# A change to a kernel

A Trainium2 kernel in raw Bass for eight cores. Each change is traced through the code before it is run; then its result is given, and at the end why.

## The inputs

From the reference program:

~~~python
kernel_name = 'mk_sandwich_d2_jaxref_1024_851b07'
~~~

The reference program's inputs, by name, type and shape, before any split over the cores:

~~~text
L0_attn_x: float32 [16, 2048, 1024]
L0_attn_wq_w: float32 [1024, 1024]
L0_attn_wq_b: float32 [1024]
L0_attn_wk_w: float32 [1024, 1024]
L0_attn_wk_b: float32 [1024]
L0_attn_wv_w: float32 [1024, 1024]
L0_attn_wv_b: float32 [1024]
L0_attn_wo_w: float32 [1024, 1024]
L0_attn_wo_b: float32 [1024]
L0_ffn_W_r: float32 [1024, 1024]
L0_ffn_W_k: float32 [1024, 1024]
L0_ffn_W_v: float32 [1024, 1024]
L0_ffn_mu_r: float32 [1024]
L0_ffn_mu_k: float32 [1024]
L1_attn_Wqkv: float32 [3072, 1024]
L1_attn_Wout: float32 [1024, 1024]
L1_ffn_w_gate: int32 [3072, 1024]
L1_ffn_w_up: int32 [3072, 1024]
L1_ffn_w_down: int32 [1024, 3072]
~~~

## The kernel

This version passes the check below. Parts that the changes do not touch are left out, as marked.

~~~python
import numpy as np
import ml_dtypes
from contextlib import ExitStack
import concourse.bass as bass
import concourse.mybir as mybir
from concourse.bass_utils import run_bass_kernel_spmd
F32 = mybir.dt.float32
BF16 = mybir.dt.bfloat16
I32 = mybir.dt.int32
ALU = mybir.AluOpType
AF = mybir.ActivationFunctionType
AX = mybir.AxisListType.X
NCORES = 8
D = 1024
# ... lines 15 to 17 left out
NSTRIPE = TOK // STRIPE
TPS = 4
NCH = D // 128
H = 16
DH = 64
BS = 256
HID = 3072
# ... lines 25 to 30 left out
class Map:
    def __init__(self, nc, offset, end):
        self.nc, self.at, self.end = nc, offset, end
    def __call__(self, name, shape, dtype):
        size = shape[1] * (4 if dtype == F32 else 2)
        t = self.nc.alloc_sbuf_tensor_at(name, shape, dtype, offset=self.at)
        self.at += -(-size // 32) * 32
        assert self.at <= self.end, (name, self.at, self.end)
        return t[:]
# ... lines 40 to 49 left out
        self.s_xn, self.s_tp, self.s_T = new("xn"), new("x_transposed"), new("xnT")
# ... lines 51 to 75 left out
    def wait_ended(self, e, me, k):
        for name in ("pe", "act", "dve", "pool", "sp"):
            if name != me:
                e.wait_ge(self.s_end[name], k)
    def leave(self, e, me):
        e.drain().then_inc(self.s_end[me], 1)
class Ring:
# ... lines 83 to 85 left out
        self.at = {key: i for i, key in enumerate(self.order)}
        self.read = []
    def bank(self, key):
        return self.banks[self.at[key] % len(self.banks)]
    def take(self, e, key, sem, value):
        i, nb = len(self.read), len(self.banks)
        assert self.order[i] == key, (self.order[i], key)
        if i >= nb:
            e.wait_ge(*self.read[i - nb])
        self.read.append((sem, value))
        return self.banks[i % nb]
class Flow:
    def __init__(self, nc, stack, tag, st, cd, x_in, x_out, k, eps_out=EPS):
        self.tag, self.cd, self.k, self.st = tag, cd, k, st
        self.x_in, self.x_out, self.eps_out = x_in, x_out, eps_out
        self.N0 = 4 * NSTRIPE * k
        self.ident = st.ident
        self.sems = Sems(nc, stack, tag)
        self.s_T, self.s_lno, self.s_ap = st.s_T, st.s_lno, st.s_ap
        self.nbo, self.rso = st.nbo, st.rso
        self.next = None
# ... lines 107 to 115 left out
        st, g = self.st, self.N0 + n
# ... lines 117 to 122 left out
    def dve_stats_in(self, e, n):
        st, g = self.st, self.N0 + n
        q, x = g % 4, st.xbuf(g)
        loaded, count = st.xsem(g)
        e.wait_ge(loaded, count)
        for hh in range(2):
            e.bn_stats(st.sti[:, q * 12 + hh * 6:q * 12 + hh * 6 + 6],
                       x[:, hh * 512:hh * 512 + 512])
        if g >= 4:
            e.wait_ge(st.s_lni, g - 3)
        e.drain()
        e.bn_aggr(st.mvi[:, 2 * q:2 * q + 2],
                  st.sti[:, q * 12:q * 12 + 12]).then_inc(st.s_mvi, 1)
    def pool_params(self, e, mv, rs, nb, q, eps):
        st = self.st
        e.tensor_scalar(st.ve, mv[:, 2 * q + 1:2 * q + 2], eps, None,
                        ALU.add).then_inc(st.s_pp, 1)
# ... lines 140 to 147 left out
        st, g = self.st, self.N0 + n
# ... lines 149 to 152 left out
    def act_xn(self, e, n):
        st, g = self.st, self.N0 + n
        q = g % 4
        e.wait_ge(st.s_lni, g + 1)
        if g >= 4:
            e.wait_ge(st.s_tp, g - 3)
        e.activation(st.xn[g % st.NXN], st.xbuf(g), AF.Identity,
                     bias=st.nbi[:, q:q + 1],
                     scale=st.rsi[:, q:q + 1]).then_inc(st.s_xn, 1)
# ... lines 162 to 172 left out
        st, g = self.st, self.N0 + n
        e.wait_ge(st.s_xn, g + 1)
        self.pe_tr(e, bank, st.xn[g % st.NXN]).then_inc(st.s_tp, 1)
    def act_xT(self, e, n, bank):
        st, g = self.st, self.N0 + n
# ... lines 178 to 180 left out
        e.activation(self.x_cols(n),
                     bank.bitcast(BF16).rearrange("p (c w) -> p c w", c=NCH),
                     AF.Copy).then_inc(st.s_T, 1)
    def sp_x_again(self, e, n):
        st, g = self.st, self.N0 + n
# ... lines 186 to 195 left out
        st, g = self.st, self.N0 + n
# ... lines 197 to 203 left out
        st, g = self.st, self.N0 + n
# ... lines 205 to 207 left out
    def dve_add(self, e, n, halves):
        st, g = self.st, self.N0 + n
# ... lines 210 to 214 left out
        for half in range(2):
            h = xt[:, half * 512:half * 512 + 512]
            e.scalar_tensor_tensor(h, halves[half], st.rso[:, q:q + 1], h,
                                   ALU.mult, ALU.add).then_inc(st.s_ap, 1)
    def act_norm(self, e, n):
# ... lines 220 to 222 left out
        e.activation(o, o, AF.Identity, bias=self.nbo[:, q:q + 1],
                     scale=self.rso[:, q:q + 1]).then_inc(self.s_nrm, 1)
    def dve_final(self, e, n):
        st, g = self.st, self.N0 + n
# ... lines 227 to 229 left out
        e.tensor_tensor(xt, xt, self.outb[n % 2], ALU.add).then_inc(st.s_ap, 2)
    def pool_store(self, e, n):
        st, g = self.st, self.N0 + n
# ... lines 233 to 235 left out
    def dve_norm_out(self, e, n):
        g, o = self.N0 + n, self.outb[n % 2]
        q = g % 4
        e.wait_ge(self.s_lno, g + 1)
        e.tensor_scalar(o, o, self.rso[:, q:q + 1], self.nbo[:, q:q + 1],
                        ALU.mult, ALU.add).then_inc(self.s_nrm, 1)
    def pool_final(self, e, n):
        st, g = self.st, self.N0 + n
# ... lines 244 to 246 left out
        e.tensor_tensor(xt, xt, self.outb[n % 2], ALU.add).then_inc(st.s_ap, 2)
# ... lines 248 to 250 left out
    def pool_load(e, sbuf, dram, cols, sem):
        e.dma_start(sbuf, dram.rearrange("(c p) h -> p c h", p=128)[:, :, cols]
                    ).then_inc(sem, 16)
class L0Attn(Flow):
    def __init__(self, nc, stack, sb, ps, st, cd, x_in, x_out, k):
        P = "p1"
# ... lines 257 to 266 left out
        self.xnT = sb(P + "_xnT", [128, NCH * 512], BF16)
# ... lines 268 to 278 left out
        n = self.sems.new
# ... lines 280 to 284 left out
        self.s_smm, self.s_msk = n("scores"), n("masked")
# ... lines 286 to 289 left out
        self.ring = Ring(self.pj, self.order())
# ... lines 291 to 326 left out
    def sp(self, e):
        cd = self.cd
        for t in range(TPS):
            self.sp_x(e, t)
        e.dma_start(self.bk, cd["l0a_bk"]).then_inc(self.s_b[0], 16)
        e.dma_start(self.bq, cd["l0a_bq"]).then_inc(self.s_b[1], 16)
        e.dma_start(self.mask4, cd["l0mask4"]).then_inc(self.s_b[2], 16)
# ... lines 334 to 351 left out
    def pool(self, e):
# ... lines 353 to 359 left out
        e.dma_start(self.bvb, self.cd["l0a_bvb"]).then_inc(self.s_bb[0], 16)
        self.pool_weight(e, 6)
        self.pool_weight(e, 7)
        e.dma_start(self.bob, self.cd["l0a_bob"]).then_inc(self.s_bb[1], 16)
# ... lines 364 to 383 left out
    def pe_feat(self, e, kind, s, co, w, sem, rel):
        bank = self.ring.take(e, (kind, s, co), rel, 8 * s + co + 1)
# ... lines 386 to 389 left out
        ins.then_inc(sem, 1)
# ... lines 391 to 394 left out
        bank = self.ring.take(e, ("kT", n), self.s_ktm, n + 1)
# ... lines 396 to 402 left out
        bank = self.ring.take(e, ("v", s, k), self.s_vf, 8 * s + k + 1)
# ... lines 404 to 408 left out
    def pe_scores(self, e, n):
# ... lines 410 to 413 left out
        for half in range(2):
            banks = [self.ring.take(e, ("s", n, q), self.s_msk, 4 * n + q + 1)
                     for q in (2 * half, 2 * half + 1)]
            for p in range(4 * half, 4 * half + 4):
                for hi in range(2):
# ... lines 419 to 424 left out
                    if p % 4 == 3:
                        ins.then_inc(self.s_smm, 1)
# ... lines 427 to 485 left out
    def pe(self, e):
        for t in range(TPS):
            self.pe_x(e, t)
        for s in range(NSTRIPE):
            n = 4 * s
            e.wait_ge(self.s_T, self.N0 + n + 4)
# ... lines 492 to 595 left out
    def dve_v(self, e, s, k):
# ... lines 597 to 600 left out
        e.tensor_tensor(self.vst[:, t * D + eh * 512:t * D + eh * 512 + 512],
                        self.ring.bank(("v", s, k)),
                        self.bvb[:, eh * 512:eh * 512 + 512],
                        ALU.add).then_inc(self.s_vf, 1)
    def dve_mask(self, e, n):
        for q in range(4):
            e.wait_ge(self.s_smm, 4 * n + q + 1)
            if n == 0 and q == 0:
                e.wait_ge(self.s_b[2], 16)
            e.tensor_tensor(self.sT[n % 2][:, q * 512:(q + 1) * 512],
                            self.ring.bank(("s", n, q)),
                            self.mask4, ALU.mult).then_inc(self.s_msk, 1)
    def dve_w(self, e, n):
# ... lines 614 to 617 left out
        for eh in range(2):
            h = slice(eh * 512, eh * 512 + 512)
            e.wait_ge(self.s_wmm, 2 * n + eh + 1)
            e.tensor_tensor(o[:, h], self.ring.bank(("w", n, eh)),
                            self.bob[:, h], ALU.add).then_inc(self.s_wf, 1)
# ... lines 623 to 626 left out
    def pe_psum_read(self, e):
        e.wait_ge(self.s_wf, 8 * NSTRIPE)
        e.wait_ge(self.s_T, self.N0 + 4 * NSTRIPE + 4)
# ... lines 630 to 660 left out
class L0Ffn(Flow):
    W, OFF = 528, 16
    def __init__(self, nc, stack, sb, ps, st, cd, x_in, x_out, k):
        P = "p2"
# ... lines 665 to 670 left out
        self.xnT = [sb(P + f"_xnT{i}", [128, NCH * self.W], BF16) for i in range(2)]
# ... lines 672 to 679 left out
        n = self.sems.new
        self.ring = Ring(self.pj, self.order())
# ... lines 682 to 719 left out
    def sp(self, e):
        self.st.wait_ended(e, "sp", self.k)
        e.dma_start(self.mur, self.cd["l0f_mur"]).then_inc(self.s_mu[0], 16)
        e.dma_start(self.muk, self.cd["l0f_muk"]).then_inc(self.s_mu[1], 16)
# ... lines 724 to 778 left out
    def pe_psum_read(self, e):
        e.wait_ge(self.s_T, self.N0 + 4 * NSTRIPE + 4)
# ... lines 781 to 799 left out
        bank = self.ring.take(e, ("k", s, co), self.s_krel, 8 * s + co + 1)
# ... lines 801 to 869 left out
    def act(self, e):
        self.st.wait_ended(e, "act", self.k)
        for s in range(NSTRIPE):
# ... lines 873 to 895 left out
            for t in range(1, TPS):
# ... lines 897 to 908 left out
                if more and t == 1:
                    self.act_xn(e, n + 11)
# ... lines 911 to 916 left out
    def dve_carry(self, e, u):
# ... lines 918 to 925 left out
        else:
            e.wait_ge(self.s_T, self.N0 + 4 * u)
# ... lines 928 to 930 left out
    def dve_d(self, e, u, c0, c1):
        if c0 == 0:
            e.wait_ge(self.s_T, self.N0 + 4 * u + 4)
# ... lines 934 to 937 left out
        e.tensor_tensor(
            self.dT.rearrange("p (c w) -> p c w", c=NCH)[:, c0:c1, :],
            x[:, c0:c1, self.OFF:self.OFF + 512],
            x[:, c0:c1, self.OFF - 1:self.OFF + 511],
            ALU.subtract).then_inc(self.s_d, c1 - c0)
    def dve_mix_r(self, e, u, c0, c1):
        x = self.x3(u)
        e.wait_ge(self.s_d, 8 * u + c1)
        if u >= 2:
            e.wait_ge(self.s_rmm, 8 * (u - 1))
        for c in range(c0, c1):
            e.scalar_tensor_tensor(
# ... lines 950 to 952 left out
                ALU.mult, ALU.add).then_inc(self.s_xr, 1)
    def dve_mix_k(self, e, u, c0, c1):
# ... lines 955 to 957 left out
        for c in range(c0, c1):
            e.scalar_tensor_tensor(
# ... lines 960 to 962 left out
                ALU.mult, ALU.add).then_inc(self.s_xk, 1)
    def dve_out(self, e, n):
        s, t = n // 4, n % 4
        o = self.outb[n % 2]
        if n >= 2:
            e.wait_ge(self.s_ap, 2 * (self.N0 + n) - 2)
        for eh in range(2):
            h = slice(eh * 512, eh * 512 + 512)
            e.wait_ge(self.s_vmm, 2 * n + eh + 1)
            e.wait_ge(self.s_rs, 2 * n + eh + 1)
            e.tensor_tensor(o[:, h], self.ring.bank(("v", n, eh)),
                            self.rsig[n % 2][:, h], ALU.mult).then_inc(self.s_out, 1)
# ... lines 975 to 978 left out
    def dve(self, e):
# ... lines 980 to 984 left out
        self.dve_stats_in(e, 4)
        e.wait_ge(self.s_mu[1], 16)
        self.dve_mix_k(e, 0, 0, NCH)
        self.dve_stats_in(e, 5)
        self.dve_carry(e, 1)
        self.dve_stats_in(e, 6)
        self.dve_stats_in(e, 7)
        for s in range(NSTRIPE):
            nxt, more, n = s + 1 < NSTRIPE, s + 2 <= NSTRIPE, 4 * s
            if more:
                self.dve_stats_in(e, n + 8)
# ... lines 996 to 998 left out
            if more:
                self.dve_stats_in(e, n + 9)
# ... lines 1001 to 1004 left out
            if more:
                self.dve_stats_in(e, n + 10)
                self.dve_stats_in(e, n + 11)
# ... lines 1008 to 1011 left out
class L1Attn(Flow):
    def __init__(self, nc, stack, sb, ps, st, cd, x_in, x_out, k):
# ... lines 1014 to 1020 stand in the diff
        super().__init__(nc, stack, P, st, cd, x_in, x_out, k)
# ... lines 1022 to 1029 stand in the diff
        self.otm = [sb(P + f"_otm{i}", [128, 2 * D], BF16) for i in range(2)]
        self.ofm = [sb(P + f"_ofm{i}", [128, D], BF16) for i in range(2)]
        self.outb = [sb(P + f"_out{i}", [128, D], F32) for i in range(2)]
# ... lines 1033 to 1038 left out
        n = self.sems.new
# ... lines 1040 to 1042 left out
        self.s_mm, self.s_ev = n("dense_mm"), n("dense_evicted")
        self.s_sw = [n("swapped0"), n("swapped1")]
        self.s_rot = n("rotated")
        self.s_smm, self.s_max, self.s_exp = n("scores"), n("max"), n("exp")
# ... lines 1047 to 1052 stand in the diff
    def dense_start(s):
        return 0 if s < 0 else 24 if s == 0 else 52 + 32 * (s - 1)
# ... lines 1055 to 1058 left out
    def g_v(self, u, t, eh):
        k = 2 * t + eh
        if u == 0:
            return 16 + k
        return self.dense_start(u - 1) + 16 + (4 if u >= 2 else 0) + k + (
            4 if k >= 4 else 0)
# ... lines 1065 to 1075 left out
    def order(self):
        for co in range(NCH):
            yield "d", self.g_q(0, co)
        for co in range(NCH):
            yield "d", self.g_k(0, co)
            if co % 2 == 1:
                yield "x", 4 + co // 2
        for k in range(8):
            yield "d", self.g_v(0, k // 2, k % 2)
        for s in range(NSTRIPE):
# ... lines 1086 to 1093 stand in the diff
    @staticmethod
    def slot_tr(s, j):
        if j in (5, 7, 9, 13) and s + 2 <= NSTRIPE:
            return [("x", 4 * s + 8 + (5, 7, 9, 13).index(j))]
        if j in (2, 3) and s >= 1:
            return [("o", s - 1, j)]
# ... lines 1100 to 1105 stand in the diff
        if j in (12, 13):
            return [self.g_w(s, j - 12, eh) for eh in range(2)]
# ... lines 1108 to 1114 left out
        return [self.g_v(s + 1, t, eh) for eh in range(2)]
    def own_cols(self, n):
        t = n % 4
        return self.xnT[(n // 4) % 2].rearrange("p (c w) -> p c w", c=NCH)[
            :, :, t * 128:t * 128 + 128]
    def act_wait_xnT(self, e, u):
        if u >= 2:
            e.wait_ge(self.s_mm, self.g_v(u - 2, 3, 1) + 1)
    def sp_swap(self, e, u, r):
# ... lines 1124 to 1126 left out
        if i >= 2:
            e.wait_ge(self.s_rot, i - 1)
# ... lines 1129 to 1132 left out
    def sp(self, e):
        self.st.wait_ended(e, "sp", self.k)
        e.dma_start(self.cmask, self.cd["l1cmask"]).then_inc(self.s_tab[2], 16)
# ... lines 1136 to 1163 left out
    def pool_weight(self, e, i):
        w, d, j = ((self.wqkv, "l1a_wqkvT", i) if i < 6 else
                   (self.wout, "l1a_woutT", i - 6))
        cols = slice(j * 512, j * 512 + 512)
        self.pool_load(e, w.rearrange("p (c h) -> p c h", c=NCH)[:, :, cols],
                       self.cd[d], cols, self.s_w[i])
    def pool_tables(self, e):
        e.dma_start(self.cosT, self.cd["l1cos"]).then_inc(self.s_tab[0], 16)
        e.dma_start(self.ssT, self.cd["l1sin"]).then_inc(self.s_tab[1], 16)
# ... lines 1173 to 1175 left out
    def pool(self, e):
        for n in range(4, 8):
            self.pool_params_in(e, n)
        self.st.wait_ended(e, "pool", self.k)
        self.pool_weight(e, 6)
# ... lines 1181 to 1186 stand in the diff
                self.pool_params_in(e, n)
            if s >= 1:
# ... lines 1189 to 1192 left out
            if s >= 1:
                self.pool_params_out(e, 4 * s - 2)
                self.pool_params_out(e, 4 * s - 1)
                self.pool_out(e, 4 * s - 2)
# ... lines 1197 to 1209 stand in the diff
    def pe_bank(self, e, g):
        return self.ring.take(e, ("d", g), self.s_ev, g + 1)
    def pe_x(self, e, n):
        self.pe_xT(e, n, self.ring.take(e, ("x", n), self.s_T, self.N0 + n + 1))
    def pe_o(self, e, s, t):
        b = t // 2
        bank = self.ring.take(e, ("o", s, t), self.s_ofm, 4 * s + t + 1)
# ... lines 1217 to 1219 left out
    def pe_qk(self, e, u, co, woff, g):
        if u == 0 and co % 4 == 0:
            e.wait_ge(self.s_w[(woff + co * 128) // 512], 16)
        bank = self.pe_bank(e, g)
        for c in range(NCH):
            o = c * self.W3 + woff + co * 128
            ins = e.matmul(bank, self.wqkv[:, o:o + 128],
                           self.xnT[u % 2][:, c * 512:(c + 1) * 512],
                           start=(c == 0), stop=(c == NCH - 1))
        ins.then_inc(self.s_mm, 1)
    def pe_v(self, e, u, t, eh):
        if u == 0 and t == 0:
            e.wait_ge(self.s_w[4 + eh], 16)
        bank = self.pe_bank(e, self.g_v(u, t, eh))
        for c in range(NCH):
            o = c * self.W3 + 2 * D + eh * 512
            ins = e.matmul(bank,
                           self.xnT[u % 2][:, c * 512 + t * 128:c * 512 + t * 128 + 128],
                           self.wqkv[:, o:o + 512],
                           start=(c == 0), stop=(c == NCH - 1))
        ins.then_inc(self.s_mm, 1)
    def pe_w(self, e, s, t, eh):
# ... lines 1242 to 1245 left out
        bank = self.pe_bank(e, self.g_w(s, t, eh))
        for c in range(NCH):
            ins = e.matmul(bank, self.ofm[t % 2][:, c * 128:(c + 1) * 128],
                           self.wout[:, c * D + eh * 512:c * D + eh * 512 + 512],
                           start=(c == 0), stop=(c == NCH - 1))
        ins.then_inc(self.s_mm, 1)
    def pe_scores(self, e, i):
        s, j = i // 16, i % 16
        b, p = j // 8, j % 8
        if j == 0:
            e.wait_ge(self.s_rot, 4 * s + 4)
# ... lines 1257 to 1261 left out
        for hi in range(2):
            r = slice(64 * hi, 64 * hi + 64)
            q, k = self.qrot[s % 2][r, :], self.krot[s % 2][r, :]
# ... lines 1265 to 1267 left out
        for hi in range(2):
            r = slice(64 * hi, 64 * hi + 64)
            q, k = self.qrot[s % 2][r, :], self.krot[s % 2][r, :]
# ... lines 1271 to 1273 left out
        for hi in range(2):
            for c0 in (0, 256):
                ins = e.matmul(
                    self.psc[:, hi * 512 + c0:hi * 512 + c0 + 128], self.ident,
                    self.cmask, start=False, stop=(c0 == 256))
        ins.then_inc(self.s_smm, 1)
# ... lines 1280 to 1288 left out
    def pe_values(self, e, i):
# ... lines 1290 to 1292 left out
        if p == 0:
            e.wait_ge(self.s_ev, self.g_v(s, 2 * b + 1, 1) + 1)
# ... lines 1295 to 1299 left out
        for hi in range(2):
# ... lines 1301 to 1306 left out
            out = self.po[:, 130 + hi * 65:130 + hi * 65 + 65]
            e.matmul(out, pt[:, o + 128:o + 256], v[0], start=True, stop=False)
# ... lines 1309 to 1315 stand in the diff
    def pe(self, e):
        self.prev.pe_psum_read(e)
        e.wait_ge(self.s_T, self.N0 + 4)
# ... lines 1319 to 1327 left out
        for s in range(NSTRIPE):
            nxt = s + 1 < NSTRIPE
            for j in range(16):
# ... lines 1331 to 1341 left out
                if j < 4 and nxt:
                    if j == 0:
                        e.wait_ge(self.s_T, self.N0 + 4 * s + 8)
# ... lines 1345 to 1356 left out
                    for eh in range(2):
                        self.pe_w(e, s, j - 12, eh)
# ... lines 1359 to 1370 stand in the diff
    def act_raw(self, e, u, r, co, g):
        i = 4 * u + r
        e.wait_ge(self.s_mm, g + 1)
        if i >= 2 and co % 4 == 0:
            e.wait_ge(self.s_rot, i - 1)
        e.activation(self.raw[i % 2][:, (co % 4) * 512:(co % 4) * 512 + 512],
                     self.ring.bank(("d", g)), AF.Copy,
                     scale=DH ** -0.5 if r < 2 else 1.0).then_inc(self.s_ev, 1)
    def act_v(self, e, u, t, eh):
        g = self.g_v(u, t, eh)
        e.wait_ge(self.s_mm, g + 1)
        if u >= 2 and eh == 0:
            e.wait_ge(self.s_omm, 16 * (u - 1))
        e.activation(
            self.v1[u % 2].rearrange("p (t h c) -> p t h c", t=TPS, h=H)
            [:, t, 8 * eh:8 * eh + 8, 0:64],
            self.ring.bank(("d", g)).rearrange("p (h c) -> p h c", c=64),
            AF.Copy).then_inc(self.s_ev, 1)
    def act_w(self, e, s, t, eh):
        g, n = self.g_w(s, t, eh), 4 * s + t
        e.wait_ge(self.s_mm, g + 1)
        if n >= 2 and eh == 0:
            e.wait_ge(self.s_ap, 2 * (self.N0 + n) - 2)
        e.activation(self.outb[n % 2][:, eh * 512:eh * 512 + 512],
                     self.ring.bank(("d", g)), AF.Copy).then_inc(self.s_ev, 1)
# ... lines 1396 to 1400 left out
    def act_exp(self, e, i):
# ... lines 1402 to 1405 left out
        for hi in range(2):
            for qt, (c0, c1) in enumerate(((0, 128), (128, 384))):
                ins = e.activation(
                    self.prob[i % 2][:, hi * 384 + c0:hi * 384 + c1],
# ... lines 1410 to 1415 stand in the diff
            self.act_raw(e, 0, co // 4, co, self.g_q(0, co))
            if co % 2 == 1:
                self.act_xn(e, 4 + co // 2)
        for co in range(NCH):
            self.act_raw(e, 0, 2 + co // 4, co, self.g_k(0, co))
            if co % 2 == 1:
                self.act_xT(e, 4 + co // 2, self.ring.bank(("x", 4 + co // 2)))
# ... lines 1423 to 1425 left out
        for s in range(NSTRIPE):
            nxt = s + 1 < NSTRIPE
            for j in range(16):
# ... lines 1429 to 1432 left out
                if j in (3, 5, 7, 12) and s + 2 <= NSTRIPE:
                    self.act_xn(e, 4 * s + 8 + (3, 5, 7, 12).index(j))
                for key in self.slot_tr(s, j):
                    if key[0] == "x":
                        self.act_xT(e, key[1], self.ring.bank(key))
# ... lines 1438 to 1450 left out
                    for eh in range(2):
                        self.act_w(e, s, j - 12, eh)
# ... lines 1453 to 1459 stand in the diff
    def rope_parts(self, u, r):
        i, off = 4 * u + r, (u % (NSTRIPE // 2)) * 512
        dst = (self.qrot if r < 2 else self.krot)[u % 2][
# ... lines 1463 to 1468 left out
        return i, dst, raw, swp, cos, sin
    def dve_rope_cos(self, e, u, r):
        i, dst, raw, swp, cos, sin = self.rope_parts(u, r)
# ... lines 1472 to 1476 left out
        if u >= 2:
            e.wait_ge(self.s_smm, 16 * (u - 1))
        e.tensor_tensor(dst, raw, cos, ALU.mult)
    def dve_rope_sin(self, e, u, r):
        i, dst, raw, swp, cos, sin = self.rope_parts(u, r)
        e.wait_ge(self.s_sw[i % 2], 64 * (i // 2 + 1))
        e.tensor_tensor(swp, swp, sin, ALU.mult)
        e.drain()
        e.tensor_tensor(dst, dst, swp, ALU.add).then_inc(self.s_rot, 1)
    def dve_max(self, e, i):
        e.wait_ge(self.s_smm, i + 1)
# ... lines 1488 to 1495 left out
    def dve_norm(self, e, i):
# ... lines 1497 to 1506 left out
        e.tensor_tensor(
# ... lines 1508 to 1510 left out
            ALU.mult).then_inc(self.s_on, 1)
    def dve_ofm(self, e, s, t):
        e.wait_ge(self.s_otp, 4 * s + t + 1)
        if t >= 2:
            e.wait_ge(self.s_mm, self.g_w(s, t - 2, 1) + 1)
        elif s >= 1:
            e.wait_ge(self.s_mm, self.g_w(s - 1, t + 2, 1) + 1)
        e.tensor_copy(self.ofm[t % 2],
                      self.ring.bank(("o", s, t)).bitcast(BF16)).then_inc(
                          self.s_ofm, 1)
    def dve_stats(self, e, n):
        s, t = n // 4, n % 4
        for eh in range(2):
# ... lines 1524 to 1529 stand in the diff
        self.st.wait_ended(e, "dve", self.k)
        for i in range(2):
# ... lines 1532 to 1537 left out
        for s in range(NSTRIPE):
            nxt, more, prv = s + 1 < NSTRIPE, s + 2 <= NSTRIPE, s >= 1
            n = 4 * s + 8
            for j in range(16):
                i = 16 * s + j
                self.dve_max(e, i)
                if i >= 2:
                    self.dve_norm(e, i - 2)
# ... lines 1546 to 1551 stand in the diff
                    self.dve_stats(e, 4 * s - {0: 3, 7: 2, 8: 1}[j])
                if j == 1 and prv:
                    self.dve_norm_out(e, 4 * s - 3)
                if j == 9 and prv:
                    self.dve_norm_out(e, 4 * s - 1)
                if j in (2, 5, 9, 11) and nxt:
                    self.dve_rope_cos(e, s + 1, (2, 5, 9, 11).index(j))
                if j in (4, 6, 12, 13) and nxt:
                    self.dve_rope_sin(e, s + 1, (4, 6, 12, 13).index(j))
                if j in (1, 3, 5, 10) and more:
                    self.dve_stats_in(e, n + (1, 3, 5, 10).index(j))
                if j == 14:
# ... lines 1564 to 1590 stand in the diff
        self.pd = [ps(P + f"_pd{i}", [128, 512], F32) for i in range(3)]
# ... lines 1592 to 1599 stand in the diff
        return self.xnT.rearrange("p (c w) -> p c w", c=NCH)[
            :, :, t * 128:t * 128 + 128]
    def act_wait_xnT(self, e, u):
        e.wait_ge(self.s_umm, 24 * u)
    def sp(self, e):
        for s in range(NSTRIPE):
            if s + 1 < NSTRIPE:
                for t in range(TPS):
# ... lines 1608 to 1626 stand in the diff
            if s + 1 < NSTRIPE:
                for t in range(TPS):
                    self.pool_params_in(e, 4 * s + 4 + t)
            for t in range(TPS):
                self.pool_params_out(e, 4 * s + t)
                self.pool_store(e, 4 * s + t)
# ... lines 1633 to 1641 stand in the diff
                    e.wait_ge(self.s_ha, i - 1)
                e.activation(self.silu[hc % 2], self.pg[(2 * hc) % 4], AF.Silu,
                             scale=1.0 / 127.0).then_inc(self.s_sil, 1)
                if s + 1 < NSTRIPE and hc in (7, 11, 15, 19):
                    self.act_xn(e, 4 * s + 4 + (hc - 7) // 4)
            if s + 1 < NSTRIPE:
# ... lines 1648 to 1656 stand in the diff
                e.wait_ge(self.s_umm, i + 1)
                e.wait_ge(self.s_sil, i + 1)
                e.tensor_tensor(self.hact[hc],
                                self.pg[(2 * hc + 1) % 4],
                                self.silu[hc % 2], ALU.mult).then_inc(self.s_ha, 1)
                if s + 1 < NSTRIPE and hc in (4, 8, 12, 16):
                    self.dve_stats_in(e, 4 * s + 4 + (hc - 4) // 4)
            for t in range(TPS):
                n = 4 * s + t
                banks = [self.pd[(2 * n + eh) % 3] for eh in range(2)]
                for eh in range(2):
                    e.wait_ge(self.s_dmm, 2 * n + eh + 1)
                    self.dve_stats_out(e, n, eh, banks[eh])
                self.dve_aggr_out(e, n)
                self.dve_add(e, n, banks)
    def pe_x(self, e, n):
# ... lines 1673 to 1698 stand in the diff
                        self.pe_x(e, 4 * s + 4 + t)
                    g = 8 * s + 2 * t + eh
                    if g >= 3:
                        e.wait_ge(self.s_ap, 2 * self.N0 + g - 2)
                    for hc in range(self.NHC):
                        if t == 0 and eh == 0:
                            e.wait_ge(self.s_ha, 24 * s + hc + 1)
                            if s == 0 and hc % 6 == 0:
                                e.wait_ge(self.s_wd[hc // 6], 16)
                        ins = e.matmul(
                            self.pd[g % 3],
                            self.hact[hc][:, t * 128:t * 128 + 128],
                            self.wd[hc // 6][:, (hc % 6) * D + eh * 512:
                                             (hc % 6) * D + eh * 512 + 512],
                            start=(hc == 0), stop=(hc == self.NHC - 1))
                    ins.then_inc(self.s_dmm, 1)
SB0, ARENA, SB1 = 16512, 16512 + 26112, 229344
W2 = ARENA
P1_AT = ARENA + 49216
W3 = SB1 - 57344
P2_AT = ARENA + 49216
class Placer:
    def __init__(self, nc, offset, end, own):
        self.row = Map(nc, offset, end)
        self.own = own
    def __call__(self, name, shape, dtype):
        for prefix, at in self.own:
            if name.startswith(prefix):
                return at(name, shape, dtype)
        return self.row(name, shape, dtype)
def _host_prep(inputs):
# ... lines 1730 to 1768 left out
    shared["l1f_wgT"] = T(np.asarray(inputs["L1_ffn_w_gate"]))
    shared["l1f_wuT"] = T(np.asarray(inputs["L1_ffn_w_up"]))
    shared["l1f_wdT"] = T(np.asarray(inputs["L1_ffn_w_down"]))
# ... lines 1772 to 1787 left out
W_SHAPES = {
# ... lines 1789 to 1795 left out
    "l1f_wgT": ([D, HID], I32), "l1f_wuT": ([D, HID], I32),
    "l1f_wdT": ([HID, D], I32),
# ... lines 1798 to 1802 left out
def build_program():
    nc = bass.Bass("TRN2", target_bir_lowering=False)
    stack = ExitStack()
    cd = {}
# ... lines 1807 to 1812 stand in the diff
    xs = [x_first] + [nc.dram_tensor(f"xmid{k}", [TOK, D], F32,
                                     kind="Internal").ap()
                      for k in range(3)] + [y_last]
    xnt1 = Map(nc, P1_AT, P1_AT + 8448)
    xnt2 = Map(nc, P1_AT, P1_AT + 8448)
    xnt2b = Map(nc, P1_AT + 8448, P1_AT + 16896)
    xnt3 = Map(nc, P1_AT, P1_AT + 8448)
# ... lines 1820 to 1826 stand in the diff
        Placer(nc, P1_AT + 8448, SB1, [("p1_xnT", xnt1)]),
        Placer(nc, P2_AT + 16896, W3,
               [("p2_xnT0", xnt2), ("p2_xnT1", xnt2b), ("p2_w", w2), ("p2_mu", w2)]),
# ... lines 1830 to 1839 stand in the diff
        with ExitStack() as own:
            def ps(n, shape, dt, own=own):
                return own.enter_context(nc.psum_tensor(n, shape, dt))[:]
            passes.append(cls(nc, stack, places[k], ps, st, cd, xs[k], xs[k + 1], k))
    for a, b in zip(passes, passes[1:]):
        a.next, b.prev = b, a
    with nc.Block() as blk:
# ... lines 1847 to 1868 left out
        def _(e):
            e.dma_start(st.ident, cd["ident"]).then_inc(st.s_ident, 16)
# ... lines 1871 to 1875 left out
def kernel(**inputs):
# ... lines 1877 to 1881 left out
    for c in range(NCORES):
        m = {n: shared[n] for n in W_SHAPES}
        m["x_in"] = x[c]
        in_maps.append(m)
# ... lines 1886 to 1888 left out
~~~

## The check

Each version is built for the chip and then run in the instruction-level simulator with its race detector on. The run must end, and the outputs must be finite and agree with the reference within bounds. A version can fail by a data race, a semaphore race, a deadlock, NaN or inf, wrong values, a read of memory that it has not written, or a refusal by the build. The simulator fills memory that was never written with NaN and refuses most reads of bytes that still belong to an earlier tile.

## Change 1, to the kernel above

~~~diff
--- before.py
+++ after.py
@@ -1014,7 +1014,6 @@
         P = "p3"
         self.W3 = 3 * D
         self.wqkv = sb(P + "_wqkv", [128, NCH * self.W3], BF16)
-        self.wout = sb(P + "_wout", [128, NCH * D], BF16)
         self.cosT = sb(P + "_cos", [128, SEQLEN], BF16)
         self.ssT = sb(P + "_ss", [128, SEQLEN], BF16)
         self.cmask = sb(P + "_cmask", [128, 128], BF16)
@@ -1022,8 +1021,11 @@
         self.xnT = [sb(P + f"_xnT{i}", [128, NCH * 512], BF16) for i in range(2)]
         self.raw = [sb(P + f"_raw{i}", [128, 2048], BF16) for i in range(2)]
         self.swp = [sb(P + f"_swp{i}", [128, 2048], BF16) for i in range(2)]
-        self.qrot = [sb(P + f"_qrot{i}", [128, NCH * 512], BF16) for i in range(2)]
-        self.krot = [sb(P + f"_krot{i}", [128, NCH * 512], BF16) for i in range(2)]
+        self.qrot, self.krot = [], []
+        for i in range(2):
+            self.qrot.append(sb(P + f"_qrot{i}", [128, NCH * 512], BF16))
+            self.krot.append(sb(P + f"_krot{i}", [128, NCH * 512], BF16))
+        self.wout = sb(P + "_wout", [128, NCH * D], BF16)
         self.v1 = [sb(P + f"_v{i}", [128, TPS * H * 65], BF16) for i in range(2)]
         self.prob = [sb(P + f"_prob{i}", [128, 768], BF16) for i in range(2)]
         self.probT = [sb(P + f"_probT{i}", [128, 768], BF16) for i in range(2)]
@@ -1047,6 +1049,7 @@
         self.s_pt, self.s_pte = n("probT"), n("probT_evicted")
         self.s_omm, self.s_on = n("values"), n("normed")
         self.s_nrm = n("out_normed")
+        self.s_th, self.s_cv = n("tanh"), n("weights_converted")
         self.s_otp, self.s_ofm = n("o_transposed"), n("ofm")
         self.ring = Ring(self.pj, self.order())
     @staticmethod
@@ -1086,8 +1089,12 @@
             for j in range(16):
                 yield from self.slot_tr(s, j)
                 yield from (("d", g) for g in self.slot_dense(s, j))
+                for hc in self.slot_fill(s, j):
+                    yield from (("g", hc), ("u", hc))
+        yield from (("g", 9), ("u", 9), ("g", 10), ("u", 10))
         for t in (2, 3):
             yield "o", NSTRIPE - 1, t
+        yield from (("g", 11), ("u", 11))
         for t in (2, 3):
             for eh in range(2):
                 yield "d", self.g_w(NSTRIPE - 1, t, eh)
@@ -1100,6 +1107,11 @@
         if j in (10, 11):
             return [("o", s, j - 10)]
         return []
+    @staticmethod
+    def slot_fill(s, j):
+        if s + 1 < NSTRIPE or j not in (3, 6, 7, 8, 9, 10, 11, 14, 15):
+            return []
+        return [(3, 6, 7, 8, 9, 10, 11, 14, 15).index(j)]
     def slot_dense(self, s, j):
         if j in (4, 5):
             return [self.g_w(s - 1, j - 2, eh) for eh in range(2)] if s >= 1 else []
@@ -1181,6 +1193,13 @@
         self.pool_weight(e, 7)
         for s in range(NSTRIPE):
             n, more = 4 * s + 8, s + 2 <= NSTRIPE
+            if s == NSTRIPE - 1:
+                e.wait_ge(self.s_cv, 16 * 12)
+                e.wait_ge(self.s_mm, self.g_v(s, 3, 1) + 1)
+                e.wait_ge(self.s_rot, 4 * NSTRIPE)
+                for i in range(3):
+                    self.next.pool_w_in(e, i)
+                self.next.pool_w_gate(e, 3)
             if s >= 1:
                 self.pool_params_out(e, 4 * s - 3)
             if more:
@@ -1197,13 +1216,13 @@
                 self.pool_out(e, 4 * s - 1)
             if more:
                 self.pool_params_in(e, n + 3)
-            if s == NSTRIPE - 1:
-                e.wait_ge(self.s_mm, self.g_v(s, 3, 1) + 1)
-                e.wait_ge(self.s_rot, 4 * NSTRIPE)
-                for b in range(2):
-                    self.next.pool_w_in(e, b)
+            if s < 6:
+                for i in (2 * s, 2 * s + 1):
+                    self.next.pool_convert(e, i, self.s_cv)
             self.pool_params_out(e, 4 * s)
             self.pool_out(e, 4 * s)
+        e.wait_ge(self.s_smm, 16 * NSTRIPE)
+        self.next.pool_w_up(e, 3)
         for n in range(4 * NSTRIPE - 3, 4 * NSTRIPE):
             self.pool_params_out(e, n)
             self.pool_out(e, n)
@@ -1309,7 +1328,12 @@
             ins = e.matmul(out, pt[:, o + 256:o + 384], v[1], start=False,
                            stop=True)
         ins.then_inc(self.s_omm, 1)
+    def pe_fill(self, e, hc):
+        nx = self.next
+        nx.pe_gate(e, 0, hc, self.ring.take(e, ("g", hc), nx.s_sil, hc + 1))
+        nx.pe_up(e, 0, hc, self.ring.take(e, ("u", hc), nx.s_ha, hc + 1))
     def pe_psum_read(self, e):
+        e.wait_ge(self.next.s_ha, 12)
         e.wait_ge(self.s_ev, self.g_w(NSTRIPE - 1, 3, 1) + 1)
         e.wait_ge(self.s_T, self.N0 + 4 * NSTRIPE + 4)
         e.wait_ge(self.s_on, 16 * NSTRIPE)
@@ -1359,12 +1383,17 @@
                 elif j >= 14 and nxt:
                     for eh in range(2):
                         self.pe_v(e, s + 1, j - 12, eh)
+                for hc in self.slot_fill(s, j):
+                    self.pe_fill(e, hc)
         n = 16 * NSTRIPE
         self.pe_values(e, n - 2)
         self.pe_probT(e, n - 1)
+        self.pe_fill(e, 9)
         self.pe_values(e, n - 1)
+        self.pe_fill(e, 10)
         for t in (2, 3):
             self.pe_o(e, NSTRIPE - 1, t)
+        self.pe_fill(e, 11)
         for t in (2, 3):
             for eh in range(2):
                 self.pe_w(e, NSTRIPE - 1, t, eh)
@@ -1410,6 +1439,13 @@
                     self.psc[:, hi * 512 + c0:hi * 512 + c1], AF.Exp,
                     bias=self.nmx[:, m + 2 * qt + hi:m + 2 * qt + hi + 1])
         ins.then_inc(self.s_exp, 1)
+    def act_fill(self, e, hc):
+        nx = self.next
+        e.wait_ge(nx.s_gmm, hc + 1)
+        if hc >= 2:
+            e.wait_ge(nx.s_ha, hc - 1)
+        e.activation(nx.silu[hc % 2], self.ring.bank(("g", hc)), AF.Tanh,
+                     scale=0.5 / 127.0).then_inc(self.s_th, 1)
     def act(self, e):
         self.st.wait_ended(e, "act", self.k)
         for co in range(NCH):
@@ -1453,7 +1489,11 @@
                 elif j >= 14 and nxt:
                     for eh in range(2):
                         self.act_v(e, s + 1, j - 12, eh)
+                for hc in self.slot_fill(s, j):
+                    self.act_fill(e, hc)
         self.act_probT(e, 16 * NSTRIPE - 1)
+        for hc in range(9, 12):
+            self.act_fill(e, hc)
         for t in (2, 3):
             for eh in range(2):
                 self.act_w(e, NSTRIPE - 1, t, eh)
@@ -1524,6 +1564,17 @@
             e.wait_ge(self.s_ev, self.g_w(s, t, eh) + 1)
             self.dve_stats_out(e, n, eh, self.outb[n % 2][:, eh * 512:eh * 512 + 512])
         self.dve_aggr_out(e, n)
+    def dve_fill(self, e, hc):
+        nx = self.next
+        sl = nx.silu[hc % 2]
+        e.wait_ge(self.s_th, hc + 1)
+        e.scalar_tensor_tensor(sl, sl, 1.0, self.ring.bank(("g", hc)),
+                               ALU.add, ALU.mult).then_inc(nx.s_sil, 1)
+        e.wait_ge(nx.s_sil, hc + 1)
+        e.wait_ge(nx.s_umm, hc + 1)
+        e.scalar_tensor_tensor(nx.hact[hc], sl, 0.5 / 127.0,
+                               self.ring.bank(("u", hc)),
+                               ALU.mult, ALU.mult).then_inc(nx.s_ha, 1)
     def dve(self, e):
         for n in range(4, 8):
             self.dve_stats_in(e, n)
@@ -1546,6 +1597,8 @@
                 for key in self.slot_tr(s, j):
                     if key[0] == "o":
                         self.dve_ofm(e, key[1], key[2])
+                for hc in self.slot_fill(s, j - 1):
+                    self.dve_fill(e, hc)
                 if j in (0, 7, 8) and prv:
                     if j == 8:
                         self.dve_norm_out(e, 4 * s - 2)
@@ -1564,27 +1617,33 @@
                     self.dve_stats(e, 4 * s)
                 if j == 15:
                     self.dve_norm_out(e, 4 * s)
+        self.dve_fill(e, 8)
         self.dve_norm(e, 16 * NSTRIPE - 2)
+        self.dve_stats(e, 4 * NSTRIPE - 3)
+        self.dve_fill(e, 9)
         self.dve_norm(e, 16 * NSTRIPE - 1)
+        self.dve_norm_out(e, 4 * NSTRIPE - 3)
+        self.dve_fill(e, 10)
         for t in (2, 3):
             self.dve_ofm(e, NSTRIPE - 1, t)
-        for n in range(4 * NSTRIPE - 3, 4 * NSTRIPE):
+        self.dve_fill(e, 11)
+        for n in range(4 * NSTRIPE - 2, 4 * NSTRIPE):
             self.dve_stats(e, n)
             self.dve_norm_out(e, n)
 class L1Ffn(Flow):
     def __init__(self, nc, stack, sb, ps, st, cd, x_in, x_out, k):
         P = "p4"
         self.NHC = HID // 128
-        self.wg = [sb(P + f"_wg{i}", [128, NCH * 768], BF16) for i in range(4)]
-        self.wu = [sb(P + f"_wu{i}", [128, NCH * 768], BF16) for i in range(4)]
+        self.wg, self.wu = [], []
+        for i in range(4):
+            self.wg.append(sb(P + f"_wg{i}", [128, NCH * 768], BF16))
+            self.wu.append(sb(P + f"_wu{i}", [128, NCH * 768], BF16))
         self.wd = [sb(P + f"_wd{i}", [128, 6 * D], BF16) for i in range(4)]
         super().__init__(nc, stack, P, st, cd, x_in, x_out, k,
                          eps_out=EPS * 127.0 ** 4)
         self.xnT = sb(P + "_xnT", [128, NCH * 512], BF16)
-        first = sb(P + "_hfirst", [128, 4 * 512], BF16)
-        rest = sb(P + "_hrest", [128, (self.NHC - 4) * 512], BF16)
-        self.hact = [first[:, c * 512:(c + 1) * 512] for c in range(4)] + [
-            rest[:, c * 512:(c + 1) * 512] for c in range(self.NHC - 4)]
+        hact = sb(P + "_hact", [128, self.NHC * 512], BF16)
+        self.hact = [hact[:, c * 512:(c + 1) * 512] for c in range(self.NHC)]
         self.silu = [sb(P + f"_sl{i}", [128, 512], F32) for i in range(2)]
         self.pg = [ps(P + f"_pg{i}", [128, 512], F32) for i in range(4)]
         self.ptr = ps(P + "_ptr", [128, 512], F32)
@@ -1592,8 +1651,8 @@
         n = self.sems.new
         self.s_gmm, self.s_umm, self.s_dmm = n("gmm"), n("umm"), n("dmm")
         self.s_sil, self.s_ha = n("silu"), n("hact")
-        self.s_wg = [n(f"wg{i}") for i in range(4)]
-        self.s_wu = [n(f"wu{i}") for i in range(4)]
+        self.s_wg = [n(f"wg{i}") for i in range(5)]
+        self.s_wu = [n(f"wu{i}") for i in range(5)]
         self.s_wd = [n(f"wd{i}") for i in range(4)]
     def own_cols(self, n):
         t = n % TPS
@@ -1608,19 +1667,34 @@
                     self.sp_x(e, 4 * s + 4 + t)
             for t in range(TPS):
                 self.sp_x_again(e, 4 * s + t)
-    def pool_w_in(self, e, b):
-        for w, d, sem in ((self.wg[b], "l1f_wgT", self.s_wg[b]),
-                          (self.wu[b], "l1f_wuT", self.s_wu[b])):
-            self.pool_load(e, w.rearrange("p (c h) -> p c h", c=NCH),
-                           self.cd[d], slice(b * 768, b * 768 + 768), sem)
+    PIECES = ((0, 384), (384, 768), (768, 1536), (1536, 2304), (2304, 3072))
+    FIRST = 12
+    def pool_convert(self, e, i, sem):
+        w, b = i // 4, i % 4
+        q = ((slice(None), slice(b * 768, b * 768 + 768)) if w < 2 else
+             (slice(b * 768, b * 768 + 768), slice(None)))
+        src = self.cd[("l1f_wgT", "l1f_wuT", "l1f_wdT")[w]]
+        dst = self.cd[("wg16", "wu16", "wd16")[w]]
+        e.dma_start(dst[q], src[q]).then_inc(sem, 16)
+    def pool_w_piece(self, e, i, ws, dram, sems):
+        c0, c1 = self.PIECES[i]
+        b = c0 // 768
+        self.pool_load(e, ws[b].rearrange("p (c h) -> p c h", c=NCH)[
+            :, :, c0 - b * 768:c1 - b * 768], self.cd[dram], slice(c0, c1), sems[i])
+    def pool_w_gate(self, e, i):
+        self.pool_w_piece(e, i, self.wg, "wg16", self.s_wg)
+    def pool_w_up(self, e, i):
+        self.pool_w_piece(e, i, self.wu, "wu16", self.s_wu)
+    def pool_w_in(self, e, i):
+        self.pool_w_gate(e, i)
+        self.pool_w_up(e, i)
     def pool_w_out(self, e, b):
         self.pool_load(e, self.wd[b].rearrange("p (c d) -> p c d", c=6),
-                       self.cd["l1f_wdT"][b * 768:b * 768 + 768, :],
+                       self.cd["wd16"][b * 768:b * 768 + 768, :],
                        slice(0, D), self.s_wd[b])
     def pool(self, e):
         self.st.wait_ended(e, "pool", self.k)
-        for b in range(2, 4):
-            self.pool_w_in(e, b)
+        self.pool_w_in(e, 4)
         for b in range(4):
             self.pool_w_out(e, b)
         for s in range(NSTRIPE):
@@ -1633,9 +1707,8 @@
         for r in range(2):
             e.wait_ge(self.st.s_st[r], 16 * 8 * NSTRIPE)
     def act(self, e):
-        self.st.wait_ended(e, "act", self.k)
-        for s in range(NSTRIPE):
-            for hc in range(self.NHC):
+        for s in range(NSTRIPE):
+            for hc in range(0 if s else self.FIRST, self.NHC):
                 i = 24 * s + hc
                 e.wait_ge(self.s_gmm, i + 1)
                 if i >= 2:
@@ -1648,9 +1721,8 @@
                 for t in range(TPS):
                     self.act_xT(e, 4 * s + 4 + t, self.ptr)
     def dve(self, e):
-        self.st.wait_ended(e, "dve", self.k)
-        for s in range(NSTRIPE):
-            for hc in range(self.NHC):
+        for s in range(NSTRIPE):
+            for hc in range(0 if s else self.FIRST, self.NHC):
                 i = 24 * s + hc
                 if s >= 1 and hc == 0:
                     e.wait_ge(self.s_dmm, 8 * s)
@@ -1673,26 +1745,32 @@
         if n >= 5:
             e.wait_ge(self.s_T, self.N0 + n)
         self.pe_xT(e, n, self.ptr)
+    def pe_half(self, e, hc, w, sem, bank):
+        for c in range(NCH):
+            o = c * 768 + (hc % 6) * 128
+            ins = e.matmul(bank, w[hc // 6][:, o:o + 128],
+                           self.xnT[:, c * 512:(c + 1) * 512],
+                           start=(c == 0), stop=(c == NCH - 1))
+        ins.then_inc(sem, 1)
+    def pe_gate(self, e, s, hc, bank):
+        if hc == 0:
+            e.wait_ge(self.s_T, self.N0 + 4 * s + 4)
+        if s == 0 and hc in (0, 3, 6, 12, 18):
+            e.wait_ge(self.s_wg[(0, 3, 6, 12, 18).index(hc)], 16)
+        self.pe_half(e, hc, self.wg, self.s_gmm, bank)
+    def pe_up(self, e, s, hc, bank):
+        if s == 0 and hc in (0, 3, 6, 12, 18):
+            e.wait_ge(self.s_wu[(0, 3, 6, 12, 18).index(hc)], 16)
+        self.pe_half(e, hc, self.wu, self.s_umm, bank)
     def pe(self, e):
         self.prev.pe_psum_read(e)
         for s in range(NSTRIPE):
-            e.wait_ge(self.s_T, self.N0 + 4 * s + 4)
-            for hc in range(self.NHC):
+            for hc in range(0 if s else self.FIRST, self.NHC):
                 i = 24 * s + hc
-                if s == 0 and hc % 6 == 0:
-                    e.wait_ge(self.s_wg[hc // 6], 16)
-                    e.wait_ge(self.s_wu[hc // 6], 16)
-                for w, sem, rel, bank in (
-                        (self.wg, self.s_gmm, self.s_sil, self.pg[(2 * hc) % 4]),
-                        (self.wu, self.s_umm, self.s_ha, self.pg[(2 * hc + 1) % 4])):
-                    if i >= 2:
-                        e.wait_ge(rel, i - 1)
-                    for c in range(NCH):
-                        o = c * 768 + (hc % 6) * 128
-                        ins = e.matmul(bank, w[hc // 6][:, o:o + 128],
-                                       self.xnT[:, c * 512:(c + 1) * 512],
-                                       start=(c == 0), stop=(c == NCH - 1))
-                    ins.then_inc(sem, 1)
+                e.wait_ge(self.s_sil, i - 1)
+                self.pe_gate(e, s, hc, self.pg[(2 * hc) % 4])
+                e.wait_ge(self.s_ha, i - 1)
+                self.pe_up(e, s, hc, self.pg[(2 * hc + 1) % 4])
             for t in range(TPS):
                 for eh in range(2):
                     if s + 1 < NSTRIPE and eh == t // 3:
@@ -1807,6 +1885,8 @@
     for name in sorted(W_SHAPES):
         shp, dt = W_SHAPES[name]
         cd[name] = nc.dram_tensor(name, shp, dt, kind="ExternalInput").ap()
+    for name, shp in (("wg16", [D, HID]), ("wu16", [D, HID]), ("wd16", [HID, D])):
+        cd[name] = nc.dram_tensor(name, shp, BF16, kind="Internal").ap()
     st = Stream(nc, stack, Map(nc, SB0, ARENA))
     x_first = nc.dram_tensor("x_in", [TOK, D], F32, kind="ExternalInput").ap()
     y_last = nc.dram_tensor("y", [TOK, D], F32, kind="ExternalOutput").ap()
@@ -1820,7 +1900,8 @@
     xnt4 = Map(nc, P1_AT, P1_AT + 8448)
     w2 = Map(nc, W2, W2 + 49216)
     w3 = Map(nc, W3, SB1)
-    w4a = Map(nc, W3, SB1)
+    w4a = Map(nc, W3 + 8192, SB1)
+    hact = Map(nc, P1_AT + 8704, P1_AT + 33280)
     w4 = Map(nc, ARENA, P1_AT)
     w4b = Map(nc, ARENA, P1_AT)
     places = [
@@ -1830,10 +1911,10 @@
         Placer(nc, P1_AT + 8448, W3,
                [("p3_xnT0", xnt3), ("p3_wqkv", w3), ("p3_cos", w3), ("p3_ss", w3),
                 ("p3_wout", w4), ("p3_qrot", w4), ("p3_krot", w4)]),
-        Placer(nc, P1_AT + 8448, W3,
-               [("p4_xnT", xnt4), ("p4_wg0", w4a), ("p4_wu0", w4a),
-                ("p4_wg1", w4a), ("p4_wu1", w4a), ("p4_hfirst", w4a),
-                ("p4_sl", w4a), ("p4_wg", w4b), ("p4_wu", w4b)]),
+        Placer(nc, P1_AT + 33280, W3 + 8192,
+               [("p4_xnT", xnt4), ("p4_hact", hact), ("p4_wg0", w4a),
+                ("p4_wu0", w4a), ("p4_wg1", w4a), ("p4_wu1", w4a),
+                ("p4_wg", w4b), ("p4_wu", w4b)]),
     ]
     passes = []
     for k, cls in enumerate((L0Attn, L0Ffn, L1Attn, L1Ffn)):
~~~

### Trace

1. Hunks in order.
   - L1Attn `__init__`: `wout` moves behind the interleaved `qrot`/`krot`. New semaphores `s_th` and `s_cv`.
   - `order`, `slot_fill`: ring keys ("g",hc) and ("u",hc) for hc 0..11, in the last stripe and its tail.
   - L1Attn `pool`: 12 cast DMAs for s<6. Early weight pieces at s = NSTRIPE-1. `pool_w_up(e, 3)` behind `s_smm`.
   - `pe_fill`, `act_fill`, `dve_fill` and their calls; `pe_psum_read` gains `s_ha, 12`. The DVE tail is interleaved.
   - L1Ffn: `wg`/`wu` interleaved, one `hact` tile, five semaphores each for `wg`/`wu`, `PIECES`, `FIRST = 12`. The loops of `pe`, `act` and `dve` start at 12 for s=0. `wait_ended` is dropped from `act` and `dve`.
   - `build_program`: three internal DRAM tensors, new maps.

2. Addresses. ARENA=42624, P1_AT=91840, W3=172000, SB1=229344. Pass 3's `w3`: `wqkv` takes 49152 bytes, 172000..221152. The 57344-byte map then leaves 8192 for cos and sin, so SEQLEN is at most 2048. Two 2048-column tables, indexed by `(u % (NSTRIPE // 2)) * 512`, put NSTRIPE at 8.
   Pass 3's `w4`: qrot0 42624, krot0 50816, qrot1 59008, krot1 67200, wout 75392..91776, under 91840.
   Pass 4: `w4a` from 180192 with 4 x 12288 = 49152 ends at 229344 exactly. `w4b`: wg2 42624, wu2 54912, wg3 67200, wu3 79488..91776. `hact` 24576 bytes fills 100544..125120 exactly. The row starts at 125120: wd 49152 to 174272, the two `silu` to 178368, limit 180192. All fit.

3. Does an early load overwrite live pass 3 data? Pieces 0 to 2 cover 180192..229344, which is `wqkv`, cos and sin. The pool waits `self.s_mm, self.g_v(s, 3, 1) + 1` and `self.s_rot, 4 * NSTRIPE`, the last readers of each.
   Gate piece 3 (wg2, 42624..54912) covers qrot0 and part of krot0, last read by scores of stripe 6. `g_v(7,3,1)` is issued at slot 15 of stripe 6, and the Trainium skill's TensorE page says matmuls complete in program order. Where in a slot the scores stand is left out.
   wu2 (54912..67200) covers krot0 and qrot1, and `self.s_smm, 16 * NSTRIPE` precedes it. Piece 4 and `wd` follow `wait_ended` in the pool.

4. Who writes `wg16`, `wu16`, `wd16` before they are read? `pool_convert` for i=0..11, two per stripe for s=0..5, gives w=0..2 and b=0..3, all covered. The wait is for 192, the whole sum, so no partial count is trusted. The cast from I32 to BF16 is on the gpsimd queue, where the Trainium skill's DMA page allows casting. Closed.

5. `hact` overlay. Row order in pass 3: cmask 256 bytes at 100288, xnT1 100544, raw0 108736, raw1, swp0, swp1 to 125120. hc 0..7 land in xnT1, last read by QKV of u=7. `dve_fill` waits `nx.s_umm, hc + 1`, behind those matmuls on the PE. hc 8 and above land in raw and swp, finished by the DVE's own rope after `s_sw`. `silu` at 174272 lies in `wqkv`; `act_fill` waits `s_gmm`, again after QKV. Closed.

6. Arithmetic. (1+tanh(g/254))·g·u·0.5/127 equals silu(g/127)·u, as before. Each `scalar_tensor_tensor` has one PSUM input. The write after read on `silu`: hc>=2 waits `s_ha >= hc-1`, the second op of hc-2. Closed.

7. Ring order. Stripe 7 slots 3,6,..,11,14,15 give hc 0..8. The tail is 9, 10, o2, o3, 11, then the dense keys, and the PE tail takes them in that sequence. Could the banks jam? The bank count is left out, so take three. Slot 7: u2 waits g1's `s_sil >= 2`, given by the DVE in its slot 7 after `dve_max` of that slot. Tail: u9 waits g8 (`dve_fill(8)`, the first call after the loop), and the second "o" waits g10, done before `dve_ofm`. No cycle shows in the printed lines.
   The pool's wait for `s_smm` 128 precedes `pool_params_out(29)`, but the scores need no later pool work; `act_w` of n=29 needs only `pool_out(27)`.

8. `s_sil` now has two incrementers: DVE to 12, then ACT. ACT's hc=12 waits `s_gmm >= 13`, and PE issues that after `self.next.s_ha, 12`, so the DVE's increments come first. Closed.

9. L1Ffn loops with `FIRST`. `for hc in range(0 if s else self.FIRST, self.NHC)` runs 12..23 at s=0. What else was keyed on hc below 12? In `dve`: `if s + 1 < NSTRIPE and hc in (4, 8, 12, 16): self.dve_stats_in(e, 4 * s + 4 + (hc - 4) // 4)`. At s=0, hc=4 and 8 never occur, so tiles 4 and 5 get no statistics; only 6 (hc=12) and 7 (hc=16) do.
   In `act`: `hc in (7, 11, 15, 19)` loses 7 and 11, so `act_xn` runs for tiles 6 and 7 only.
   Are tiles 4 and 5 served elsewhere? `dve_fill` and `act_fill` contain no such call. L1Attn's DVE does `n = 4*s+8` under `more`, so it ends at 4·6+8+3 = 35, which is pass 4's tile 3. Its new tail has only `dve_stats` (output side). Nothing added calls `next.dve_stats_in` or `next.act_xn`.

10. Following the counts, N0=96 in pass 4. On entry, `s_mvi` and `s_lni` stand at 100. DVE hc=12 runs `dve_stats_in(6)` and raises `s_mvi` to 101. The pool runs `pool_params_in(e, 4 * s + 4 + t)` for t=0..3. Its body is left out, but its `s_lni` count is what `act_xn` waits on, one per tile. At best tile 4 consumes the count meant for tile 6, and `s_lni` reaches 101.
    ACT at hc=15 issues its silu (`s_sil` 16) and then `act_xn(6)`: `e.wait_ge(st.s_lni, g + 1)` with g=102 asks for 103. DVE hc=16 waits `s_sil >= 17`, which ACT has not given, so `dve_stats_in(7)` behind it is not reached.
    `s_mvi` stays 101, and even a further increment would make only 102. ACT waits for the pool, the pool for the DVE, the DVE for ACT. The PE follows: its hc=18 gate waits `s_sil >= 17`.

11. Could a different report come first? The stale pool read of `mvi` for tile 4 touches column 0, last written for g=96 and ordered by earlier counts. `dve_stats_in(6)` writes columns 4 and 5 after `s_lni >= 99`. Neither is an unordered access.

12. Weighing. Placement, overlays, conversion, ring order and arithmetic hold as far as the printed lines reach. The certain fault on every schedule is the two statistics and two normalizations dropped with hc 0..11 of the first stripe, which leaves ACT waiting for `s_lni` 103 for ever. The forecast is a hang in the first stripe of the last pass.

Verdict before the run: it deadlocks (chance of passing: 3 in 100).

### Result

The version deadlocked.

~~~text
DeadlockException: Deadlock detected!
simulate(): machine quiescent with 5 timeline(s) still parked — deadlock:
  Core 0: ACT waits for DVE, DVE waits for SP, SP waits for ACT.
  Core 0: ACT is stuck at I-22987 (EventSemaphore, just before kernel.py:1716): p4_hact (Sem206) is 13 and must be >= 14. DVE I-27493 (TensorTensor, kernel.py:1731) would add 1, but comes 8 instructions after I-27485, where DVE is stuck; 178 more instructions would add to it.
  Core 0: DVE is stuck at I-27485 (EventSemaphore, just before kernel.py:129): x_loaded0 (Sem100) is 800 and must be >= 816. SP I-31461 (DMACopy, kernel.py:122) would add 16, but comes 2 instructions after I-31459, where SP is stuck; 12 more instructions would add to it.
  Core 0: SP is stuck at I-31459 (EventSemaphore, just before kernel.py:122): xn (Sem110) is 100 and must be >= 101. ACT I-22991 (Activation, kernel.py:159) would add 1, but comes 4 instructions after I-22987, where ACT is stuck; 25 more instructions would add to it.
  Core 0: PE is stuck at I-14203 (EventSemaphore, just before kernel.py:1751): p4_hact (Sem206) is 13 and must be >= 14. DVE I-27493 (TensorTensor, kernel.py:1731) would add 1, but comes 8 instructions after I-27485, where DVE is stuck; 178 more instructions would add to it.
  Core 0: PL is stuck at I-30332 (EventSemaphore, just before kernel.py:138): in_mean_var (Sem108) is 100 and must be >= 101. DVE I-27490 (BNStatsAggregate, kernel.py:134) would add 1, but comes 5 instructions after I-27485, where DVE is stuck; 25 more instructions would add to it.
~~~

## Trying a fix

Step 9 found it. DVE's x_loaded0 wait (800, needs 816) is the hc=12 call for tile 6. SP's xn wait (100, needs 101) needs tile 4's act_xn, dropped with hc=7. A repair must supply both skipped tiles' calls on both engines within hc 12 to 23.

~~~diff
--- before.py
+++ after.py
@@ -1716,6 +1716,7 @@
                 e.activation(self.silu[hc % 2], self.pg[(2 * hc) % 4], AF.Silu,
                              scale=1.0 / 127.0).then_inc(self.s_sil, 1)
-                if s + 1 < NSTRIPE and hc in (7, 11, 15, 19):
-                    self.act_xn(e, 4 * s + 4 + (hc - 7) // 4)
+                at = (7, 11, 15, 19) if s else (14, 16, 18, 20)
+                if s + 1 < NSTRIPE and hc in at:
+                    self.act_xn(e, 4 * s + 4 + at.index(hc))
             if s + 1 < NSTRIPE:
                 for t in range(TPS):
@@ -1732,6 +1733,7 @@
                                 self.pg[(2 * hc + 1) % 4],
                                 self.silu[hc % 2], ALU.mult).then_inc(self.s_ha, 1)
-                if s + 1 < NSTRIPE and hc in (4, 8, 12, 16):
-                    self.dve_stats_in(e, 4 * s + 4 + (hc - 4) // 4)
+                at = (4, 8, 12, 16) if s else (12, 14, 16, 18)
+                if s + 1 < NSTRIPE and hc in at:
+                    self.dve_stats_in(e, 4 * s + 4 + at.index(hc))
             for t in range(TPS):
                 n = 4 * s + t
~~~

All four tiles now get statistics at hc 12, 14, 16, 18 and normalization at 14, 16, 18, 20. Each statistics call comes before its normalization, and tile 6's load needs only tile 4's xn, which ACT reaches once s_ha is 13, given before the DVE's hc=16 statistics. The counts therefore close. The remaining risk is a fault in the later stripes or the down projection that the hang hid; the printed overlays and waits there look ordered. Chance of passing: 87 in 100.

The patched version passed the check.

The pass confirms the cause and cures the fault; the patched version was not run on a chip. The change's overlap stays, but no run tested either hunk alone. "A repair must supply" the calls "within hc 12 to 23" is too strong: tiles 4 and 5 could be served in the fill or tail of `L1Attn`. That tile 6's load "needs only tile 4's xn" guesses at the left-out body of the load.

## Why change 1 failed

A side call keyed on a loop index disappears with the trip that carried it. `for hc in range(0 if s else self.FIRST, self.NHC)` moves the products of the first trips into pass 3, but `dve_fill` and `act_fill` carry neither `dve_stats_in` nor `act_xn`. Before the change, the trips from 0 protected these calls. The Trainium skill's page on debugging hangs lists unsatisfiable waits as a cause, so a chip would stall too (not run).

The trace in hindsight. The forecast was right; step 9 decided it. Steps 10 to 12 go wrong on the route. Step 10: "raises `s_mvi` to 101" is false: it stays 100, as DVE stops in the load wait of `dve_stats_in(6)`. "`s_lni` reaches 101" is false: the pool is parked before its tile-4 work. "ACT at hc=15 issues its silu" is false: it waits for `s_ha` 14. PE stops there too, not at "its hc=18 gate". Step 11 weighs a pool read and a DVE write that never run. Step 12's "waiting for `s_lni` 103" is false. Step 10's cycle of ACT, pool and DVE is false too: ACT waits for DVE, DVE for SP and SP for ACT, the pool is only parked beside them, and DVE never reaches hc 16. SP was left out of the trace; its load body is not printed. Step 7 guessed three banks. The patched version's pass settles overlay and ring doubts in the simulator only.

To carry over. When a loop's first pass is shortened because its work moved elsewhere, list every side call keyed on the loop index and check that each dropped index has its call re-issued, in order, before a wait counts it.
